# A change to a kernel

A Trainium2 kernel in raw Bass. Each change is traced through the code before it is run; then its result is given, and at the end why.

## The inputs

From the reference program:

~~~python
kernel_name = 'mk_conv_preact_d2_conv_nchw32_r4_a6f6dc'
_drawn_inputs = setup_inputs
def setup_inputs(seed: int=0):
    np.random.seed(seed)
    _w = jnp.asarray
    def _rec_inputs():
        import jax
        import jax.numpy as jnp
        _gk = jax.random.key(seed)
        x = -0.0003482 + 1 * jax.random.normal(jax.random.fold_in(_gk, 1), (16, 32, 48, 48), jnp.float32)
        return x
    x = _rec_inputs()
    def _L0_conv_setup():
        import jax, jax.numpy as jnp
        import numpy as np
        K = 9
        PAD = 4
        N_OUT, C_IN = (32, 32)
        def _gaussian_kernels(weight, k):
            sx, sy = (weight[..., 0], weight[..., 1])
            rad = weight[..., 2] / 180.0 * jnp.pi
            c, s = (jnp.cos(rad), jnp.sin(rad))
            sx2, sy2 = (sx * sx, sy * sy)
            a = c * c * sx2 + s * s * sy2
            b = c * s * (sx2 - sy2)
            d = s * s * sx2 + c * c * sy2
            det = a * d - b * b
            ia, ib, id_ = (d / det, -b / det, a / det)
            ax = jnp.arange(k, dtype=jnp.float32) - k // 2
            xx = ax[None, :]
            yy = ax[:, None]
            q = ia[..., None, None] * (xx * xx) + 2.0 * ib[..., None, None] * (xx * yy) + id_[..., None, None] * (yy * yy)
            ker = jnp.exp(-0.5 * q)
            return ker / jnp.sum(ker, axis=(-2, -1), keepdims=True)
        key = jax.random.key(seed)
        k1, k2, k3, k4, k5 = jax.random.split(key, 5)
        x = jax.random.normal(k1, (16, C_IN, 48, 48), jnp.float32)
        sx = jax.random.uniform(k2, (N_OUT, C_IN), jnp.float32, 0.2, 4.0)
        sy = jax.random.uniform(k3, (N_OUT, C_IN), jnp.float32, 0.2, 4.0)
        th = jax.random.uniform(k4, (N_OUT, C_IN), jnp.float32, 0.0, 2.0 * np.pi)
        weight = jnp.stack([sx, sy, th], axis=-1)
        bias = jax.random.normal(k5, (N_OUT,), jnp.float32) * 0.01
        return {'x': x, 'weight': weight, 'bias': bias}
    _L0_conv_all = _L0_conv_setup()
    _L0_conv_in = {k: v for k, v in _L0_conv_all.items() if k in ('weight', 'bias')}
    del _L0_conv_all
    def _L1_conv_setup():
        import jax, jax.numpy as jnp
        import numpy as np
        key = jax.random.key(seed)
        k1, k2 = jax.random.split(key)
        x = jax.random.normal(k1, (8, 32, 63, 63), dtype=jnp.float32)
        weight = jax.random.normal(k2, (32, 32, 5, 5), dtype=jnp.float32)
        return {'x': x, 'weight': weight}
    _L1_conv_all = _L1_conv_setup()
    _L1_conv_in = {k: v for k, v in _L1_conv_all.items() if k in ('weight',)}
    del _L1_conv_all
    return {'x': x, 'L0_conv_weight': _L0_conv_in['weight'], 'L0_conv_bias': _L0_conv_in['bias'], 'L1_conv_weight': _L1_conv_in['weight']}
def setup_inputs(seed=0):
    import zlib
    import numpy as np
    out = dict(_drawn_inputs(seed))
    spreads = {}
    factors = {'L0_conv_bias': 8.0}
    for name, (base, spread) in spreads.items():
        noise = np.random.default_rng([zlib.crc32(name.encode()), seed]).standard_normal(out[name].shape)
        drawn = base * np.exp(spread * noise) if base else spread * noise
        out[name] = jnp.asarray(drawn.astype(out[name].dtype))
    for name, factor in factors.items():
        out[name] = (out[name] * factor).astype(out[name].dtype)
    return out
~~~

## The kernel

This version passes the check below. Parts that the changes do not touch are left out, as marked.

~~~python
from contextlib import ExitStack
import numpy as np
import concourse.bass as bass
from concourse import mybir
ALU = mybir.AluOpType
ACT = mybir.ActivationFunctionType
AX_X, AX_XY = mybir.AxisListType.X, mybir.AxisListType.XY
F32 = mybir.dt.float32
F16 = mybir.dt.float16
BF16 = mybir.dt.bfloat16
I32 = mybir.dt.int32
P = 128
B, C, H, W = 16, 32, 48, 48
RB = P // C
T = H // RB
IMG = 2
NP = B // IMG
NQ = NP // 2
QI = 2 * IMG
# ... lines 20 to 24 left out
PAD1 = 4
G1 = 3
GROUP_ORDER = (1, 0, 2)
KB1, KB2 = 3, 2
NE = KB1 * RB
NW2 = KB2 * RB
OUTN = 384
# ... lines 32 to 41 left out
OWN = (1, 2, 0, 3, 4)
# ... lines 43 to 50 left out
OUT_FACTORS = (1 / 2, -1 / 2, 1.0, -1.0)
NF = len(OUT_FACTORS)
EPS = 1e-5
ROUND = 12582912.0
ROOT_BITS = float(0x5F3759DF + 6 * 2**23)
TWO_PI = 6.2831850
SMALL = 9
JUNK = C * KB2 * RB * K2 // 2
# ... lines 59 to 65 stand in the diff
    yy = (RB * (e // RB) - e % RB + kr - PAD1).astype(np.float32)
    mask = np.where(np.abs(yy) <= PAD1, 0.0, -1e30).astype(np.float32)
# ... lines 68 to 74 stand in the diff
            return ctx.enter_context(nc.sbuf_tensor(name, shape, dt))
        def sem(name):
            return ctx.enter_context(nc.semaphore(name))
        X = sb("X", [P, NP * PAIR])
# ... lines 79 to 93 left out
        mb = {c: sb(f"mb{c}", [P, OUTN]) for c in (1, 2)}
        ps = {c: sb(f"ps{c}", [P, OUTN]) for c in (1, 2)}
        pd = {c: sb(f"pd{c}", [P, OUTN]) for c in (1, 2)}
        bias_c = {c: sb(f"bias{c}", [P, 1]) for c in (1, 2)}
        warm = sb("warm", [P, 1])
        junk = sb("junk", [P, 2, JUNK], BF16)
        sums = {c: sb(f"sums{c}", [P, 2 * QI]) for c in (1, 2)}
# ... lines 101 to 110 stand in the diff
        rnd = sb("rnd", [P, 2, C])
        rnd2 = sb("rnd2", [P, 2, C])
        frac = sb("frac", [P, 2, C])
        sc = sb("sc", [P, 2, C])
        scq = rnd
        wq = sb("wq", [P, 2, C])
# ... lines 117 to 128 stand in the diff
        stage = sb("stage", [P, C, NW2 * K2])
        g2t = sb("g2t", [P, 4, K2, P])
# ... lines 131 to 136 left out
        banks = ctx.enter_context(nc.psum_tensor("banks", [P, 8, 512], F32))
# ... lines 138 to 140 left out
        x_loaded = [sem(f"x_loaded{n}") for n in range(NP)]
        tab_loaded = sem("tab_loaded")
        prm_loaded = sem("prm_loaded")
        bias_loaded = sem("bias_loaded")
        stage_loaded = sem("stage_loaded")
        z_loaded = [sem(f"z_loaded{b}") for b in range(2)]
        stored = sem("stored")
        pads_zero = sem("pads_zero")
        consts_set = sem("consts_set")
        ones_set = sem("ones_set")
        weights_added = sem("weights_added")
        plain_sums = sem("plain_sums")
        sums_done = {c: sem(f"sums{c}_done") for c in (1, 2)}
        stat_mm = sem("stat_mm")
        stat_read = sem("stat_read")
        small = {c: sem(f"small{c}") for c in (1, 2)}
        first_step_done = sem("first_step_done")
        std_done = {c: sem(f"std{c}_done") for c in (1, 2)}
        norm_done = {c: sem(f"norm{c}_done") for c in (1, 2)}
        parts_done = sem("parts_done")
        s_done = {c: sem(f"s{c}_done") for c in (1, 2)}
        turning = sem("turning")
        turned = {(i, part): sem(f"turned{i}{part}") for i in MIRROR for part in ("h", "l")}
        hi_done = {c: sem(f"hi{c}_done") for c in (1, 2)}
        lo_done = {c: sem(f"lo{c}_done") for c in (1, 2)}
        conv_mm = {c: sem(f"conv{c}_mm") for c in (1, 2)}
        m_read = {c: sem(f"m_read{c}") for c in (1, 2)}
# ... lines 168 to 174 stand in the diff
        wl1_done = sem("wl1_done")
        sums2_ready = sem("sums2_ready")
        ends2_ready = sem("ends2_ready")
        wh2_done = sem("wh2_done")
        wl2_done = sem("wl2_done")
# ... lines 180 to 211 left out
        def slot(j):
            return work[:, SLOT[j] * K1 * P:(SLOT[j] + 1) * K1 * P].rearrange("p (k e) -> p k e", k=K1)
        def weight1(i):
            return block1(0) if i == 0 else slot(i)
        def per_output(v, n):
            return v[:, :].unsqueeze(1).to_broadcast([P, n, C])
        def per_row(v):
# ... lines 219 to 224 stand in the diff
            return stage[:, :, :].rearrange("p o (e j) -> p j e o", j=K2)[:, :, e0:e0 + RB, :]
        def w2_at(i):
# ... lines 227 to 229 left out
        PADDED2 = ((1, 1 + W, 1, 0, W, 1), (0, W2, W2 - 1, 1, 3, 1), (W + 1, W + 3, 1, W - 2, W - 4, -1))
# ... lines 231 to 235 left out
        MARK = {}
        @block.sync
        def _(sp):
            def load(n):
                sp.dma_start(pair(n), dram_pair(x, n)).then_inc(x_loaded[n], 16)
            def shift(n):
                zf, src = Z[n % 2], pair(n)
                sp.wait_ge(out_done[1], 20 * (n // 2 + 1))
                wait(sp, norm_done[2], IMG * (n - 1))
                done = z_loaded[n % 2]
                sp.dma_start(zf[C:P, 0:PAIR], src[0:P - C, :]).then_inc(done, 16)
                sp.dma_start(zf[0:C, ROW:ROW + PAIR], src[P - C:P, :]).then_inc(done, 16)
# ... lines 248 to 252 left out
            def turn(at, i, part, w):
                sp.wait_ge(turning, at + 1)
                for k in range(RB):
                    sp.dma_start(w[1][(RB - 1 - k) * C:(RB - k) * C, i, :],
                                 turn_at[k * C:(k + 1) * C, at % 4, :]).then_inc(turned[i, part], 16)
# ... lines 258 to 267 stand in the diff
                turn(2 * at, i, "h", wh)
                turn(2 * at + 1, i, "l", wl)
            for qd in range(NQ):
# ... lines 271 to 276 left out
            sp.wait_ge(out_done[2], 5 * NP - 1)
            sp.dma_start(tile_rows(dram_pair(out, NP - 1))[:, :, 0:2 * ROW], tile_rows(pair(NP - 1))[:, :, 0:2 * ROW]).then_inc(stored, 16)
            sp.wait_ge(stored, 16 * (NP + 1))
        @block.vector
        def _(dve):
            count = [0]
            def done(ins):
                count[0] += 1
                ins.then_inc(dve_w, 1)
            def stage_end():
                dve.wait_ge(dve_w, count[0])
            tt, ts, stt = nc.vector.tensor_tensor, nc.vector.tensor_scalar, nc.vector.scalar_tensor_tensor
            def angles():
                dve.wait_ge(prm_loaded, 16)
                done(ts(turn[:, 0, :], prm[:, :, 2], 1.0 / 360.0, None, ALU.mult))
                done(ts(turn[:, 1, :], prm[:, :, 2], 1.0 / 360.0, 0.25, ALU.mult, ALU.add))
                stage_end()
                done(ts(rnd[:, :, :], turn[:, :, :], ROUND, None, ALU.add))
                stage_end()
                done(ts(rnd2[:, :, :], rnd[:, :, :], -ROUND, None, ALU.add))
                stage_end()
                done(tt(frac[:, :, :], turn[:, :, :], rnd2[:, :, :], ALU.subtract))
# ... lines 299 to 355 stand in the diff
                dve.wait_ge(exp_done, at + 1)
                at = slice(3 * g, 3 * g + 3)
                done(tt(slot(2)[:, at, :], block1(0)[:, at, :], block1(2)[:, at, :], ALU.add))
# ... lines 359 to 371 stand in the diff
                done(nc.vector.reciprocal(krec[:, :], ksum[:, :]))
                MARK["krec"] = count[0]
            def kernel_scale():
                dve.wait_ge(dve_w, MARK["krec"])
                done(ts(rs[:, :], krec[:, :], W_SCALE, None, ALU.mult))
                MARK["scale1"] = count[0]
# ... lines 378 to 381 left out
            def scaled(v, key, first=0, taps=K1):
                at = slice(first, first + taps)
                dve.wait_ge(dve_w, MARK["scale1"])
# ... lines 385 to 389 left out
            def low_kernel(k):
                i = OWN[k]
                for at, g in enumerate(GROUP_ORDER if k == 0 else (0,)):
                    dve.wait_ge(wh1_done, at + 1 if k == 0 else G1 + k)
                    at = slice(3 * g, 3 * g + 3) if k == 0 else slice(0, K1)
                    tt(wl[1][:, i, :].rearrange("p (k e) -> p k e", k=K1)[:, at, :], weight1(i)[:, at, :],
                       wh[1][:, i, :].rearrange("p (k e) -> p k e", k=K1)[:, at, :], ALU.subtract).then_inc(wl1_done, 1)
# ... lines 397 to 400 left out
            def layer2_scale():
                dve.wait_ge(stat_mm, READS.index("mean") + 1)
                ts(wclamp[:, :], WMEAN, 1e-30, None, ALU.max).then_inc(stat_read, 1)
# ... lines 404 to 412 left out
            def low_layer2():
                dve.wait_ge(sums2_ready, 2)
                dve.wait_ge(ends2_ready, 2)
                for k, i in enumerate(S2):
                    dve.wait_ge(wh2_done, k + 1)
                    stt(wl[2][:, i, :], flat2(g2t[:, i, :, :]), wsc[:, 0:1], wh[2][:, i, :], ALU.mult,
                        ALU.subtract).then_inc(wl2_done, 1)
            def first_stats():
# ... lines 421 to 437 left out
                stt(gof[1][:, :], mean, -1.0, rcp[1][:, :], ALU.mult, ALU.mult).then_inc(small[1], 1)
            def small_stats(c, n):
# ... lines 440 to 446 left out
                stt(msq[c][:, :], mean, -1.0, mean, ALU.mult, ALU.mult).then_inc(small[c], 2)
# ... lines 448 to 450 left out
                ts(vare[c][:, :], var[c][:, :], 0.0, EPS, ALU.max, ALU.add).then_inc(small[c], 1)
# ... lines 452 to 454 left out
                stt(msq[c][:, :], vare[c][:, :], -0.5 / (X_SCALE * X_SCALE), rcp[c][:, :], ALU.mult, ALU.mult).then_inc(small[c], 1)
# ... lines 456 to 458 left out
                stt(gsc[c][:, :], var[c][:, :], 1.5, rcp[c][:, :], ALU.add, ALU.mult).then_inc(small[c], 1)
                dve.wait_ge(small[c], at + 8)
                stt(gof[c][:, :], mean, -1.0, gsc[c][:, :], ALU.mult, ALU.mult).then_inc(small[c], 1)
# ... lines 462 to 476 left out
            def stream1(qd, i):
                wait(dve, hi_done[1], 8 * qd)
                wait(dve, lo_done[1], 8 * qd)
                if i in (1, 2):
                    parts_at(qd, 2)
                    ins = tt(s1_at(i), even("U"), odd("U"), ALU.add if i == 1 else ALU.subtract)
                elif i == 0:
                    parts_at(qd, 5)
                    ins = stt(s1_at(0), even("A"), -5.25, s1_at(0), ALU.mult, ALU.add)
                elif i == 7:
                    parts_at(qd, 6)
                    ins = stt(s1_at(7), odd("B"), -5.25, s1_at(7), ALU.mult, ALU.add)
                elif i in (3, 4):
                    parts_at(qd, 7)
                    ins = stt(s1_at(i), even("U"), 0.5, odd("U"), ALU.mult, ALU.add if i == 3 else ALU.subtract)
                else:
                    parts_at(qd, 8)
                    ins = stt(s1_at(i), odd("A"), 0.5 if i == 5 else -0.5, even("A"), ALU.mult, ALU.add)
                ins.then_inc(s_done[1], 1)
            def ends1(qd):
                wait(dve, hi_done[1], 8 * qd)
                wait(dve, lo_done[1], 8 * qd)
                part(tt(s1_at(0), d1(0), d1(6), ALU.subtract))
                part(tt(s1_at(7), d1(7), d1(1), ALU.subtract))
            def wide1(qd):
                parts_at(qd, 4)
                dve.wait_ge(s_done[1], 8 * qd + 2)
                part(stt(part_two("U"), part_two("B"), 4.0, part_two("A"), ALU.mult, ALU.add))
                dve.wait_ge(s_done[1], 8 * qd + 3)
                parts_at(qd, 7)
                part(stt(part_two("A"), part_two("A"), 4.0, part_two("B"), ALU.mult, ALU.add))
            def low_half(c, n, k):
# ... lines 509 to 512 left out
                tt(lo[c][:, i, :], src, hi[c][:, i, :], ALU.subtract).then_inc(lo_done[c], 1)
            def streams2(n):
                dve.wait_ge(norm_done[2], IMG * (n + 1))
                wait(dve, hi_done[2], 4 * n)
                wait(dve, lo_done[2], 4 * n)
                tt(tiled2(s32_2[:, 1, :]), d2(n, 1), d2(n, 2), ALU.add).then_inc(s_done[2], 1)
                tt(tiled2(s32_2[:, 2, :]), d2(n, 2), d2(n, 1), ALU.subtract).then_inc(s_done[2], 1)
                tt(tiled2(s32_2[:, 0, :]), d2(n, 0), d2(n, 2), ALU.subtract).then_inc(s_done[2], 1)
                tt(tiled2(s32_2[:, 3, :]), d2(n, 1), d2(n, 3), ALU.subtract).then_inc(s_done[2], 1)
# ... lines 522 to 528 stand in the diff
                dve.wait_ge(m_read[1], 3 * qd + g + 1)
                wait(dve, out_done[1], 20 * qd + (0, 6, 14)[g])
                stt(ps[1][:, :], product1(k), f, mb[1][:, :], ALU.mult, ALU.add).then_inc(mid_done[1], 1)
                stt(pd[1][:, :], product1(k), -f, mb[1][:, :], ALU.mult, ALU.add).then_inc(mid_done[1], 1)
            def rows1(qd, g):
                for which, src, factors in ((0, ps, EVEN_ROWS), (1, pd, ODD_ROWS)):
                    dve.wait_ge(mid_done[1], 6 * qd + 2 * g + which + 1)
                    for i in range(3):
                        k = 2 * i + which
                        if g > 0:
                            dve.wait_ge(out_done[1], 20 * qd + 8 if g == 1 else 20 * qd + 8 + 3 * which + i + 1)
                        stt(out1(qd, k), tiled1(src[1][:, :]), factors[g][i], out1(qd, k), ALU.mult, ALU.add).then_inc(out_done[1], 1)
            def end1(qd, k):
                row = 0 if k == 2 else M1 - 1
                dve.wait_ge(conv_mm[1], 8 * qd + k + 1)
                dve.wait_ge(out_done[1], 20 * qd + 6)
                stt(out1(qd, row), tiled1(product1(k)), UNIT, out1(qd, row), ALU.mult, ALU.add).then_inc(out_done[1], 1)
            def middle2(n):
                dve.wait_ge(conv_mm[2], 4 * n + 2)
                dve.wait_ge(m_read[2], n + 1)
                wait(dve, out_done[2], 5 * n)
                stt(ps[2][:, :], product2(n, 1), osc2[:, 0:1], mb[2][:, :], ALU.mult, ALU.add).then_inc(mid_done[2], 1)
                stt(pd[2][:, :], product2(n, 1), osc2[:, 1:2], mb[2][:, :], ALU.mult, ALU.add).then_inc(mid_done[2], 1)
            def rows2(n):
                for k, (src, m) in enumerate(((ps, 1), (pd, 2), (ps, 1))):
                    dve.wait_ge(mid_done[2], 2 * n + m)
                    tt(out2(n, k), out2(n, k), tiled2(src[2][:, :]), ALU.add).then_inc(out_done[2], 1)
            def end2(n, k):
                row = 0 if k == 2 else M2 - 1
                dve.wait_ge(conv_mm[2], 4 * n + k + 1)
                dve.wait_ge(out_done[2], 5 * n + (1 if k == 2 else 3))
                stt(out2(n, row), tiled2(product2(n, k)), osc2[:, k:k + 1], out2(n, row), ALU.mult, ALU.add).then_inc(out_done[2], 1)
            def last_plain_sum(i):
                dve.wait_ge(out_done[1], 20 * NQ)
                dve.wait_ge(stat_mm, READS.index((2, NQ - 2)) + 1)
                nc.vector.tensor_reduce(sums[2][:, i:i + 1], image(2 * NQ - 2 + i // IMG, i % IMG), AX_XY, ALU.add).then_inc(plain_sums, 1)
            def streams1_near(qd):
                outer_sum1(qd)
                inner1(qd)
                near1(qd)
# ... lines 569 to 578 stand in the diff
            def low_halves(c, n, ks):
                for k in ks:
                    low_half(c, n, k)
            def first_quad():
# ... lines 583 to 595 stand in the diff
                inner1(0)
                kernel_scale()
                stream1(0, 1)
                scaled(slot(1), ("weights1", 1), 3, 3)
                scaled(slot(1), ("weights1", 0), 0, 3)
                block_sums(2, 2)
                dve.wait_ge(dve_w, MARK["blocks", 2])
# ... lines 603 to 607 left out
                dve.wait_ge(dve_w, MARK["block1"])
# ... lines 609 to 621 left out
                dve.wait_ge(dve_w, MARK["block2"])
# ... lines 623 to 630 left out
                dve.wait_ge(dve_w, MARK["weights", 3])
# ... lines 632 to 657 left out
            def second_quad():
# ... lines 659 to 670 left out
                rows1(1, 1)
                streams2(1)
                low_halves(2, 1, range(2))
                middle1(1, 2)
                rows1(1, 2)
                low_halves(2, 1, range(2, 4))
# ... lines 677 to 739 stand in the diff
                    last_plain_sum(i)
                middle2(n)
                rows2(n)
                low_halves(2, n + 1, range(2))
                end2(n, 2)
                low_halves(2, n + 1, range(2, 4))
# ... lines 746 to 755 left out
                middle2(n + 2)
                rows2(n + 2)
                low_halves(2, n + 3, range(2))
                end2(n + 2, 2)
                low_halves(2, n + 3, range(2, 4))
                end2(n + 2, 3)
# ... lines 762 to 774 stand in the diff
                if qd > 0:
                    act.wait_ge(stat_mm, READS.index((c, qd - 1)) + 1)
                waste = junk[:, c - 1, 0:T * W].rearrange("p (t x) -> p t x", t=T)
                kinds = ((1, ACT.Square),) if shared else ((0, ACT.Identity), (1, ACT.Square))
                count = len(kinds) * images[0]
                for i in images:
                    n, m = 2 * qd + i // IMG, i % IMG
                    if c == 1:
                        act.wait_ge(x_loaded[n], 16)
                    for kind, function in kinds:
                        wait(act, sums_done[c], 2 * QI * qd + count)
                        col = QI * kind + i
                        nc.scalar.activation(waste, image(n, m), function,
                                             accum_out=sums[c][:, col:col + 1]).then_inc(sums_done[c], 1)
                        count += 1
            def standard_deviation(c, qd):
                act.wait_ge(small[c], SMALL * qd + 4)
                nc.scalar.activation(std[c][:, :], vare[c][:, :], ACT.Sqrt,
                                     scale=1.0 / (X_SCALE * X_SCALE)).then_inc(std_done[c], 1)
            def normalise1(qd, images=range(QI)):
                act.wait_ge(small[1], SMALL * (qd + 1))
                wait(act, s_done[1], 8 * qd)
                act.wait_ge(pads_zero, 2)
                for i in images:
                    h, m = i // IMG, i % IMG
                    for t in range(TILES1):
                        dst = P1[:, TILES1 * h + t, :].rearrange("p (r m x) -> p r m x", m=IMG, x=W)[:, 1 - t:ROWS1 - t, m, :]
                        src = image(2 * qd + h, m)[:, (M1 - 1) * t:(M1 - 1) * t + ROWS1 - 1, :]
                        ins = nc.scalar.activation(dst, src, ACT.Identity, bias=gof[1][:, i:i + 1], scale=gsc[1][:, i:i + 1])
                    ins.then_inc(norm_done[1], 1)
            def normalise2(n):
                qd = n // 2
                act.wait_ge(small[2], SMALL * (qd + 1))
                act.wait_ge(z_loaded[n % 2], ZDMA * 16 * (n // 2 + 1))
                wait(act, s_done[2], 4 * (n - 1))
                for m in range(IMG):
                    i = (n % 2) * IMG + m
                    src = Z[n % 2].rearrange("p (t m x) -> p t m x", m=IMG, x=W)[:, :, m, :]
                    dst = P2[n % 2].rearrange("p (t m x) -> p t m x", m=IMG, x=W2)[:, :, m, :]
                    for d0, d1_, ds_, s0, s1, ss in PADDED2:
                        ins = nc.scalar.activation(dst[:, :, d0:d1_:ds_], src[:, :, s0:s1:ss], ACT.Identity,
                                                   bias=gof[2][:, i:i + 1], scale=gsc[2][:, i:i + 1])
                    ins.then_inc(norm_done[2], 1)
# ... lines 818 to 824 left out
            def high_halves(c, n, ks):
                for k in ks:
                    high_half(c, n, k)
            def read_m1(qd, g):
                k = (0, 4, 6)[g]
                act.wait_ge(conv_mm[1], 8 * qd + k + 1)
                wait(act, mid_done[1], 6 * qd + 2 * g)
                src = banks[:, BANKS1[k], 0:OUTN]
                nc.scalar.activation(mb[1][:, :], src, ACT.Identity, bias=bias_c[1 if g == 0 else 2][:, 0:1],
                                     scale=FIRST1[g]).then_inc(m_read[1], 1)
# ... lines 835 to 844 stand in the diff
                i = OWN[k]
                dst = wh[1][:, i, :].rearrange("p (k e) -> p k e", k=K1)
                if k == 0:
                    for g in groups:
                        act.wait_ge(dve_w, MARK["weights1", g])
                        at = slice(3 * g, 3 * g + 3)
                        nc.scalar.copy(dst[:, at, :], weight1(i)[:, at, :]).then_inc(wh1_done, 1)
                else:
                    act.wait_ge(dve_w, MARK["weights", i])
                    nc.scalar.copy(dst, weight1(i)).then_inc(wh1_done, 1)
            def turn_kernel(at, i, part):
                own = MIRROR[i]
                count = G1 + OWN.index(own)
                act.wait_ge(wh1_done if part is wh else wl1_done, count)
# ... lines 859 to 873 left out
            def high_layer2():
                act.wait_ge(dve_w, MARK["scale2"])
                act.wait_ge(sums2_ready, 2)
                act.wait_ge(ends2_ready, 2)
                for i in S2:
                    nc.scalar.mul(wh[2][:, i, :], flat2(g2t[:, i, :, :]), wsc[:, 0:1]).then_inc(wh2_done, 1)
            act.wait_ge(dve_w, MARK["angle"])
# ... lines 881 to 899 left out
            act.wait_ge(bias_loaded, 16)
# ... lines 901 to 934 left out
            high_halves(2, 1, range(2))
            normalise1(2, range(2, 4))
            high_halves(2, 1, range(2, 4))
            channel_sums(1, 3)
            read_m2(1)
            high_halves(1, 2, range(2))
# ... lines 941 to 972 stand in the diff
            channel_sums(2, NQ - 1, range(2), shared=True)
            high_halves(2, n + 1, range(2, 3))
            channel_sums(2, NQ - 1, range(2, 4), shared=True)
            high_halves(2, n + 1, range(3, 4))
            standard_deviation(2, NQ - 1)
            read_m2(n + 1)
# ... lines 979 to 987 left out
        def _(pool):
            for h in range(2):
                nc.gpsimd.memset(P1[:, TILES1 * h, 0:ROW], 0.0)
# ... lines 991 to 1002 stand in the diff
                at = READS.index(key)
                if at > 0:
                    pe.wait_ge(first_step_done, 1)
                wait(pe, stat_read, at - 1)
            def stats(c, qd):
                shared = c == 2 and qd == NQ - 1
# ... lines 1009 to 1018 left out
            def conv1(qd, k):
                i = S1[k]
                dst = banks[:, BANKS1[k], 0:OUTN].rearrange("p (r x) -> p r x", x=W)
# ... lines 1022 to 1024 left out
                first = (1, 0, 2)
                for part, (wbuf, xbuf) in enumerate(((wh, hi), (wh, lo), (wl, hi))):
# ... lines 1027 to 1030 left out
                    for at, t in enumerate(taps):
                        if qd == 0 and part != 1 and at == 0 and i in MIRROR:
                            pe.wait_ge(turned[i, "h" if part == 0 else "l"], 16 * RB)
                        elif qd == 0 and part != 1 and (at % 3 == 0 if k == 0 else at == 0):
                            done = wh1_done if part == 0 else wl1_done
                            pe.wait_ge(done, at // G1 + 1 if k == 0 else G1 + OWN.index(i))
                        dx = t - PAD1
                        o0, o1 = max(0, -dx), W - max(0, dx)
                        src = xbuf[1][:, i, :].rearrange("p (r x) -> p r x", x=W)
                        ins = nc.tensor.matmul(dst[:, :, o0:o1], wbuf[1][:, i, t * P:(t + 1) * P], src[:, :, o0 + dx:o1 + dx],
                                               start=(part == 0 and at == 0), stop=(part == 2 and at == K1 - 1))
# ... lines 1042 to 1048 stand in the diff
                    if part == 1:
                        pe.wait_ge(lo_done[2], 4 * n + k + 1)
                    src = xbuf[2][:, i, :].rearrange("p (r x) -> p r x", x=W2)
# ... lines 1052 to 1063 left out
            def layer1(qd, k):
                bank = BANKS1[k]
                if bank in held:
                    pe.wait_ge(*held[bank])
# ... lines 1068 to 1074 stand in the diff
                    pe.wait_ge(wh2_done, k + 1)
                    pe.wait_ge(wl2_done, k + 1)
                conv2(n, k)
                held[bank] = READ2[k](n)
            pe.wait_ge(tab_loaded, 16)
# ... lines 1080 to 1112 left out
def kernel(x, L0_conv_weight, L0_conv_bias, L1_conv_weight):
# ... lines 1114 to 1120 left out
    arrays = {
        "x": np.ascontiguousarray(np.asarray(x).reshape(NP, IMG, C, T, RB, W).transpose(4, 2, 0, 3, 1, 5).reshape(P, NP * PAIR)),
        "w0": np.ascontiguousarray(np.tile(np.asarray(L0_conv_weight).transpose(1, 0, 2), (RB, 1, 1))),
        "bias": np.ascontiguousarray(np.tile(np.asarray(L0_conv_bias), RB).reshape(P, 1)),
# ... lines 1125 to 1134 left out
~~~

## The check

Each version is built for the chip and then run in the instruction-level simulator with its race detector on. The run must end, and the outputs must be finite and agree with the reference within bounds. A version can fail by a data race, a semaphore race, a deadlock, NaN or inf, wrong values, a read of memory that it has not written, or a refusal by the build. The simulator fills memory that was never written with NaN and refuses most reads of bytes that still belong to an earlier tile.

## Change 1, to the kernel above

~~~diff
--- before.py
+++ after.py
@@ -59,7 +59,7 @@
 WARMING = 13
 ZDMA = 6
 BANKS1 = (0, 1, 2, 3, 4, 0, 1, 5)
-BANKS2 = ((6, 2, 3, 0), (1, 4, 5, 6))
+BANKS2 = ((6, 2, 3, 0), (1, 4, 5, 6)) * 3 + ((2, 3, 0, 1), (4, 5, 6, 2))
 def table_constants():
     kr = np.arange(P)[:, None] // C
     e = np.arange(NE)[None, :]
@@ -68,7 +68,8 @@
     grp = (np.arange(P) % C) // (C // GROUPS)
     gm = (grp[:, None] == grp[None, :]).astype(np.float32) / np.float32(N_GROUP)
     fac = np.tile(np.array(OUT_FACTORS) / (X_SCALE * W_SCALE), (P, 1))
-    return np.concatenate([yy, yy * yy, mask, gm, fac], axis=1).astype(np.float32)
+    squares = np.tile(np.arange(1, PAD1 + 1) ** 2, (P, 1))
+    return np.concatenate([yy, yy * yy, mask, gm, fac, squares], axis=1).astype(np.float32)
 def build(nc, x, w0, bias, w1, tables, out):
     with ExitStack() as ctx:
         def sb(name, shape, dt=F32):
@@ -101,10 +102,11 @@
         mom = {c: sb(f"mom{c}", [P, 2, QI]) for c in (1, 2)}
         msq, var, vare, std, rcp, gsc, gof = ({c: sb(f"{k}{c}", [P, QI]) for c in (1, 2)}
                                               for k in ("msq", "var", "vare", "std", "rcp", "gsc", "gof"))
-        tab = sb("tab", [P, 3 * NE + P + NF])
+        tab = sb("tab", [P, 3 * NE + P + NF + PAD1])
         yy_t, yy2_t, mask_t = (tab[:, i * NE:(i + 1) * NE] for i in range(3))
         group_t = tab[:, 3 * NE:3 * NE + P]
-        factor_t = tab[:, 3 * NE + P:]
+        factor_t = tab[:, 3 * NE + P:3 * NE + P + NF]
+        squares_t = tab[:, 3 * NE + P + NF:]
         osc2 = sb("osc2", [P, NF])
         prm = sb("prm", [P, C, 3])
         turn = sb("turn", [P, 2, C])
@@ -117,12 +119,9 @@
         q = sb("q", [P, 16, C])
         bt = s32_1[:, 4, :].rearrange("p (e o) -> p e o", o=C)
         ca = s32_1[:, 0:4, :]
-        def ca_rows(k):
-            return ca[:, k - 1, :].rearrange("p (e o) -> p e o", o=C)
-        ak = sb("ak", [P, 4, C])
+        ak = sb("ak", [P, PAD1, C])
         arg = sb("arg", [P, K1, NE * C])
         ker = arg
-        ksg = sb("ksg", [P, G1, C])
         ksum = sb("ksum", [P, C])
         krec = sb("krec", [P, C])
         rs = sb("rs", [P, C])
@@ -168,7 +167,6 @@
         mid_done = {c: sem(f"mid{c}_done") for c in (1, 2)}
         out_done = {c: sem(f"out{c}_done") for c in (1, 2)}
         dve_w = sem("dve_w")
-        exponents_pool = sem("exponents_pool")
         sin_done = sem("sin_done")
         exp_done = sem("exp_done")
         wh1_done = sem("wh1_done")
@@ -219,6 +217,7 @@
             return v.unsqueeze(2).to_broadcast([P, NE, C])
         def per_chan(v):
             return v.unsqueeze(1).to_broadcast([P, NE, C])
+        twice = slot(4)[:, 0:G1, :]
         centre = arg[:, PAD1, :].rearrange("p (e o) -> p e o", o=C)
         def block2(b):
             e0 = (KB2 - 1 - b) * RB
@@ -258,10 +257,10 @@
             def store(n):
                 sp.wait_ge(out_done[2], 5 * (n + 1))
                 sp.dma_start(dram_pair(out, n), pair(n)).then_inc(stored, 16)
+            sp.dma_start(prm[:, :, :], w0).then_inc(prm_loaded, 16)
             load(0)
             load(1)
             sp.dma_start(stage[:, :, :], w1).then_inc(stage_loaded, 16)
-            sp.dma_start(bias_c[1][:, :], bias).then_inc(bias_loaded, 16)
             for n in range(2, NP):
                 load(n)
             for at, i in enumerate(MIRROR):
@@ -299,57 +298,50 @@
                 MARK["angle"] = count[0]
             def covariance():
                 mul = ALU.mult
-                done(tt(wq[:, 0, :], prm[:, :, 0], prm[:, :, 0], mul))
-                done(tt(wq[:, 1, :], prm[:, :, 1], prm[:, :, 1], mul))
+                done(tt(wq[:, :, :], prm[:, :, 0:2].rearrange("p o a -> p a o"), prm[:, :, 0:2].rearrange("p o a -> p a o"), mul))
+                stage_end()
+                done(tt(q[:, 5, :], wq[:, 0, :], wq[:, 1, :], ALU.subtract))
                 dve.wait_ge(sin_done, 1)
                 done(tt(scq[:, :, :], sc[:, :, :], sc[:, :, :], mul))
                 done(tt(q[:, 0, :], sc[:, 0, :], sc[:, 1, :], mul))
                 stage_end()
-                done(tt(q[:, 1, :], scq[:, 1, :], wq[:, 0, :], mul))
-                done(tt(q[:, 2, :], scq[:, 0, :], wq[:, 1, :], mul))
-                done(tt(q[:, 3, :], scq[:, 0, :], wq[:, 0, :], mul))
-                done(tt(q[:, 4, :], scq[:, 1, :], wq[:, 1, :], mul))
-                done(tt(q[:, 5, :], wq[:, 0, :], wq[:, 1, :], ALU.subtract))
-                stage_end()
-                done(tt(q[:, 6, :], q[:, 1, :], q[:, 2, :], ALU.add))
-                done(tt(q[:, 7, :], q[:, 3, :], q[:, 4, :], ALU.add))
+                done(tt(q[:, 1:5, :].rearrange("p (a b) o -> p a b o", a=2), wq[:, :, :].unsqueeze(2).to_broadcast([P, 2, 2, C]),
+                        scq[:, :, :].unsqueeze(1).to_broadcast([P, 2, 2, C]), mul))
                 done(tt(q[:, 8, :], q[:, 0, :], q[:, 5, :], mul))
                 stage_end()
+                done(tt(q[:, 6:8, :], q[:, 2:0:-1, :], q[:, 3:5, :], ALU.add))
+                done(tt(q[:, 10, :], q[:, 8, :], q[:, 8, :], mul))
+                stage_end()
                 done(tt(q[:, 9, :], q[:, 6, :], q[:, 7, :], mul))
-                done(tt(q[:, 10, :], q[:, 8, :], q[:, 8, :], mul))
                 stage_end()
                 done(tt(q[:, 11, :], q[:, 9, :], q[:, 10, :], ALU.subtract))
                 stage_end()
                 done(nc.vector.reciprocal(q[:, 12, :], q[:, 11, :]))
                 stage_end()
-                done(stt(q[:, 13, :], q[:, 7, :], -0.5, q[:, 12, :], mul, mul))
-                done(tt(q[:, 14, :], q[:, 8, :], q[:, 12, :], mul))
-                done(stt(q[:, 15, :], q[:, 6, :], -0.5, q[:, 12, :], mul, mul))
-                stage_end()
-                MARK["quadratic"] = count[0]
+                done(stt(q[:, 13:15, :], q[:, 6:8, :], -0.5, q[:, 12, :].unsqueeze(1).to_broadcast([P, 2, C]), mul, mul))
+                done(tt(q[:, 15, :], q[:, 8, :], q[:, 12, :], mul))
+                stage_end()
             def exponent_parts():
                 mul = ALU.mult
                 dve.wait_ge(tab_loaded, 16)
-                done(tt(centre, per_row(yy2_t), per_chan(q[:, 15, :]), mul))
-                for k in range(1, 5):
-                    done(ts(ak[:, k - 1, :], q[:, 13, :], float(k * k), None, mul))
+                done(tt(centre, per_row(yy2_t), per_chan(q[:, 13, :]), mul))
+                done(tt(ak[:, :, :], squares_t.unsqueeze(2).to_broadcast([P, PAD1, C]),
+                        q[:, 14, :].unsqueeze(1).to_broadcast([P, PAD1, C]), mul))
                 stage_end()
                 done(tt(centre, centre, per_row(mask_t), ALU.add))
-                stage_end()
-                MARK["centre"] = count[0]
-                for k in (3, 2, 1):
-                    done(tt(ca_rows(k), centre, per_chan(ak[:, k - 1, :]), ALU.add))
-                    MARK["offset", k] = count[0]
+                done(tt(bt[:, :, :], per_row(yy_t), per_chan(q[:, 15, :]), mul))
+                stage_end()
+            def offsets(first, last):
+                n = last - first + 1
+                at = slice(first - 1, last)
+                done(tt(ca[:, at, :].rearrange("p k (e o) -> p k e o", o=C), centre.unsqueeze(1).to_broadcast([P, n, NE, C]),
+                        ak[:, at, :].unsqueeze(2).to_broadcast([P, n, NE, C]), ALU.add))
+                stage_end()
             def exponents(g):
                 btf = bt[:, :, :].rearrange("p e o -> p (e o)")
                 for t in range(3 * g, 3 * g + 3):
                     k = t - PAD1
                     if k != 0:
-                        if abs(k) == PAD1:
-                            dve.wait_ge(exponents_pool, 2)
-                        else:
-                            dve.wait_ge(exponents_pool, 1)
-                            dve.wait_ge(dve_w, MARK["offset", abs(k)])
                         done(stt(arg[:, t, :], btf, float(k), ca[:, abs(k) - 1, :], ALU.mult, ALU.add))
                 MARK["exponents", g] = count[0]
             def block_sums(g, at):
@@ -359,13 +351,11 @@
                 stage_end()
                 done(tt(slot(1)[:, at, :], slot(2)[:, at, :], block1(1)[:, at, :], ALU.add))
                 MARK["blocks", g] = count[0]
-            def tap_sums(g):
-                dve.wait_ge(dve_w, MARK["blocks", g])
-                at = slice(3 * g, 3 * g + 3)
-                done(nc.vector.tensor_reduce(ksg[:, g, :], slot(1)[:, at, :].rearrange("p k (r o) -> p o (k r)", o=C), AX_X, ALU.add))
             def kernel_sum():
-                stage_end()
-                done(stt(ksum[:, :], ksg[:, 0, :], 2.0, ksg[:, 1, :], ALU.mult, ALU.add))
+                dve.wait_ge(dve_w, MARK["blocks", 0])
+                done(stt(twice, slot(1)[:, 0:3, :], 2.0, slot(1)[:, 3:6, :], ALU.mult, ALU.add))
+                stage_end()
+                done(nc.vector.tensor_reduce(ksum[:, :], twice.rearrange("p k (r o) -> p o (k r)", o=C), AX_X, ALU.add))
                 MARK["ksum"] = count[0]
             def kernel_reciprocal():
                 dve.wait_ge(dve_w, MARK["ksum"])
@@ -522,7 +512,7 @@
             def product1(k):
                 return banks[:, BANKS1[k], 0:OUTN]
             def product2(n, k):
-                return banks[:, BANKS2[n % 2][k], 0:OUTN]
+                return banks[:, BANKS2[n][k], 0:OUTN]
             def middle1(qd, g):
                 k, f = (1, 5, 7)[g], FIRST1[g]
                 dve.wait_ge(conv_mm[1], 8 * qd + k + 1)
@@ -569,10 +559,11 @@
                 stream1(qd, 1)
                 stream1(qd, 2)
                 far1(qd)
-            def streams1_far(qd):
+            def streams1_ends(qd):
                 ends1(qd)
                 stream1(qd, 0)
                 stream1(qd, 7)
+            def streams1_wide(qd):
                 wide1(qd)
                 for i in (3, 4, 5, 6):
                     stream1(qd, i)
@@ -583,13 +574,14 @@
                 angles()
                 covariance()
                 exponent_parts()
+                offsets(1, 1)
                 exponents(1)
+                offsets(2, PAD1)
                 exponents(0)
                 first_stats()
                 exponents(2)
                 for at, g in enumerate((1, 0)):
                     block_sums(g, at)
-                    tap_sums(g)
                 kernel_sum()
                 outer_sum1(0)
                 kernel_reciprocal()
@@ -677,63 +669,62 @@
                 evict2(0)
                 streams1_near(2)
                 low_halves(1, 2, range(2))
-                ends1(2)
-                stream1(2, 0)
-                stream1(2, 7)
+                streams1_ends(2)
                 low_halves(1, 2, range(2, 4))
                 middle2(1)
                 rows2(1)
-                wide1(2)
-                for i in (3, 4, 5, 6):
-                    stream1(2, i)
+                small_stats(1, 3)
+                streams1_wide(2)
                 low_halves(1, 2, range(4, 8))
                 end2(1, 2)
                 end2(1, 3)
-                small_stats(1, 3)
             def evict2(n):
                 middle2(n)
                 rows2(n)
                 end2(n, 2)
                 end2(n, 3)
-            def layer2_pairs(qd):
-                a, b = 2 * qd - 4, 2 * qd - 3
-                middle2(a)
-                rows2(a)
-                low_halves(2, b, range(2))
-                end2(a, 2)
-                low_halves(2, b, range(2, 4))
-                end2(a, 3)
-                middle2(b)
-                rows2(b)
-                end2(b, 2)
-                end2(b, 3)
-            def step(qd):
-                a, b = 2 * qd - 4, 2 * qd - 3
-                if qd > 2:
-                    layer2_pairs(qd)
-                small_stats(2, qd - 1)
-                if qd + 1 < NQ:
-                    streams1_near(qd + 1)
-                middle1(qd, 0)
-                rows1(qd, 0)
-                streams2(a + 2)
-                low_halves(2, a + 2, range(4))
-                if qd + 1 < NQ:
-                    low_halves(1, qd + 1, range(2))
-                end1(qd, 2)
-                end1(qd, 3)
-                if qd + 1 < NQ:
-                    streams1_far(qd + 1)
-                    low_halves(1, qd + 1, range(2, 4))
-                middle1(qd, 1)
-                rows1(qd, 1)
-                streams2(b + 2)
-                if qd + 1 < NQ:
-                    low_halves(1, qd + 1, range(4, 6))
-                middle1(qd, 2)
-                rows1(qd, 2)
-                if qd + 1 < NQ:
-                    low_halves(1, qd + 1, range(6, 8))
+            def third_quad():
+                small_stats(2, 1)
+                middle1(2, 0)
+                rows1(2, 0)
+                end1(2, 2)
+                end1(2, 3)
+                streams2(2)
+                low_halves(2, 2, range(4))
+                middle1(2, 1)
+                rows1(2, 1)
+                streams1_near(3)
+                low_halves(1, 3, range(2))
+                streams2(3)
+                middle1(2, 2)
+                rows1(2, 2)
+                low_halves(2, 3, range(2))
+                middle2(2)
+                rows2(2)
+                low_halves(2, 3, range(2, 4))
+                end2(2, 2)
+                end2(2, 3)
+            def fourth_quad():
+                streams1_ends(3)
+                low_halves(1, 3, range(2, 4))
+                middle2(3)
+                rows2(3)
+                streams1_wide(3)
+                low_halves(1, 3, range(4, 8))
+                end2(3, 2)
+                end2(3, 3)
+                small_stats(2, 2)
+                middle1(3, 0)
+                rows1(3, 0)
+                streams2(4)
+                low_halves(2, 4, range(4))
+                end1(3, 2)
+                end1(3, 3)
+                middle1(3, 1)
+                rows1(3, 1)
+                streams2(5)
+                middle1(3, 2)
+                rows1(3, 2)
             def last_steps():
                 n = 2 * NQ - 4
                 for i in range(QI):
@@ -762,13 +753,13 @@
                 evict2(n + 3)
             first_quad()
             second_quad()
-            for qd in range(2, NQ):
-                step(qd)
+            third_quad()
+            fourth_quad()
             last_steps()
         @block.scalar
         def _(act):
-            act.dma_start(prm[:, :, :], w0).then_inc(prm_loaded, 16)
             act.dma_start(tab[:, :], tables).then_inc(tab_loaded, 16)
+            act.dma_start(bias_c[1][:, :], bias).then_inc(bias_loaded, 16)
             def channel_sums(c, qd, images=range(QI), shared=False):
                 if c == 2:
                     act.wait_ge(out_done[1], 20 * (qd + 1))
@@ -835,10 +826,9 @@
             def read_m2(n):
                 act.wait_ge(conv_mm[2], 4 * n + 1)
                 wait(act, mid_done[2], 2 * n)
-                nc.scalar.activation(mb[2][:, :], banks[:, BANKS2[n % 2][0], 0:OUTN], ACT.Identity,
+                nc.scalar.activation(mb[2][:, :], banks[:, BANKS2[n][0], 0:OUTN], ACT.Identity,
                                      bias=bias_c[2][:, 0:1], scale=osc2[:, 0:1]).then_inc(m_read[2], 1)
             def kernel_exponentials(g):
-                act.wait_ge(exponents_pool, 2)
                 act.wait_ge(dve_w, MARK["exponents", g])
                 nc.scalar.activation(ker[:, 3 * g:3 * g + 3, :], arg[:, 3 * g:3 * g + 3, :], ACT.Exp).then_inc(exp_done, 1)
             def high_kernel(k, groups=GROUP_ORDER):
@@ -941,32 +931,32 @@
             channel_sums(2, 1, range(2))
             high_halves(1, 2, range(2, 4))
             channel_sums(2, 1, range(2, 4))
+            standard_deviation(1, 3)
             high_halves(1, 2, range(4, 8))
-            standard_deviation(1, 3)
-            for qd in range(2, NQ):
-                a, b = 2 * qd - 4, 2 * qd - 3
-                if qd > 2:
-                    read_m2(a)
-                    high_halves(2, b, range(4))
-                    read_m2(b)
-                    channel_sums(2, qd - 1)
-                standard_deviation(2, qd - 1)
-                read_m1(qd, 0)
-                if qd + 1 < NQ:
-                    normalise1(qd + 1)
-                normalise2(a + 2)
-                high_halves(2, a + 2, range(4))
-                if qd + 1 < NQ:
-                    high_halves(1, qd + 1, range(2))
-                normalise2(b + 2)
-                if qd + 1 < NQ:
-                    high_halves(1, qd + 1, range(2, 4))
-                read_m1(qd, 1)
-                if qd + 1 < NQ:
-                    high_halves(1, qd + 1, range(4, 6))
-                read_m1(qd, 2)
-                if qd + 1 < NQ:
-                    high_halves(1, qd + 1, range(6, 8))
+            read_m1(2, 0)
+            normalise1(3, range(2))
+            standard_deviation(2, 1)
+            normalise2(2)
+            high_halves(2, 2, range(4))
+            normalise1(3, range(2, 4))
+            read_m1(2, 1)
+            normalise2(3)
+            high_halves(1, 3, range(2))
+            read_m1(2, 2)
+            read_m2(2)
+            high_halves(2, 3, range(4))
+            channel_sums(2, 2, range(2))
+            high_halves(1, 3, range(2, 4))
+            read_m2(3)
+            channel_sums(2, 2, range(2, 4))
+            high_halves(1, 3, range(4, 8))
+            read_m1(3, 0)
+            standard_deviation(2, 2)
+            normalise2(4)
+            high_halves(2, 4, range(4))
+            normalise2(5)
+            read_m1(3, 1)
+            read_m1(3, 2)
             n = 2 * NQ - 4
             read_m2(n)
             high_halves(2, n + 1, range(2))
@@ -991,12 +981,6 @@
                 nc.gpsimd.memset(P1[:, TILES1 * h + 1, (ROWS1 - 1) * ROW:], 0.0).then_inc(pads_zero, 1)
             nc.gpsimd.memset(bias_c[2][:, :], 0.0).then_inc(consts_set, 1)
             nc.gpsimd.memset(ones[:, :], 1.0 / P).then_inc(ones_set, 1)
-            tt = nc.gpsimd.tensor_tensor
-            pool.wait_ge(tab_loaded, 16)
-            pool.wait_ge(dve_w, MARK["quadratic"])
-            tt(bt[:, :, :], per_row(yy_t), per_chan(q[:, 14, :]), ALU.mult).then_inc(exponents_pool, 1)
-            pool.wait_ge(dve_w, MARK["centre"])
-            tt(ca_rows(4), centre, per_chan(ak[:, 3, :]), ALU.add).then_inc(exponents_pool, 1)
         @block.tensor
         def _(pe):
             def bank7(key):
@@ -1042,7 +1026,7 @@
                 ins.then_inc(conv_mm[1], 1)
             def conv2(n, k):
                 i = S2[k]
-                dst = banks[:, BANKS2[n % 2][k], 0:OUTN].rearrange("p (r x) -> p r x", x=W)
+                dst = banks[:, BANKS2[n][k], 0:OUTN].rearrange("p (r x) -> p r x", x=W)
                 for part, (wbuf, xbuf) in enumerate(((wh, hi), (wh, lo), (wl, hi))):
                     if part == 0:
                         pe.wait_ge(hi_done[2], 4 * n + k + 1)
@@ -1068,7 +1052,7 @@
                 conv1(qd, k)
                 held[bank] = READ1[k](qd)
             def layer2(n, k):
-                bank = BANKS2[n % 2][k]
+                bank = BANKS2[n][k]
                 if bank in held:
                     pe.wait_ge(*held[bank])
                 if n == 0:
~~~

### Trace

1. Diff, in order.
 - BANKS2 becomes eight rows (n = 0..7); rows 6 and 7 move to banks 2,3,0,1 and 4,5,6,2.
 - `table_constants` appends `squares` (4 columns); `tab` grows by PAD1 and `factor_t` is bounded.
 - `ca_rows`, `ksg` and `exponents_pool` go; `twice` becomes a view of slot 4.
 - The prm load moves to the sync queue, the bias load to the scalar queue.
 - `covariance` is rewritten with fused operands over q[1:5], q[6:8], q[13:15].
 - `exponent_parts` now also writes `bt`; `offsets` is new; `exponents` loses its waits.
 - `tap_sums` goes; `kernel_sum` uses `twice`.
 - `first_quad` interleaves `offsets` with `exponents`; later quads are written out on DVE and ACT.
 - `kernel_exponentials` loses its wait on `exponents_pool`; GpSimd loses two adds and its waits.
 - `product2`, `read_m2`, `conv2` and `layer2` index BANKS2[n].

2. BANKS2. NP = 16/2 = 8, and 2 × 3 + 2 = 8 rows, so n = 7 indexes the last row. The reader (`product2`, `read_m2`), the writer (`conv2`) and the guard (`layer2`) use the same index. A new tenant of a bank waits on `held[bank]`, keyed by bank number, so the moved rows wait on whoever read that bank last. The PE issue order and READ2 are left out; nothing printed contradicts the guard.

3. Table. Columns are 3·12 + 128 + 4 + 4 = 172. `factor_t` is 164:168 and `squares_t` 168:172; the concatenation is yy, yy², mask, gm, fac, squares, each 12, 12, 12, 128, 4, 4. The order matches. The DRAM declaration is left out. `exponent_parts` waits `tab_loaded` 16 before reading `squares_t`.

4. Covariance values. Does fusing permute anything? q[1:5] viewed as (a b) is wq[a]·scq[b]: q1 = sx²s², q2 = sx²c², q3 = sy²s², q4 = sy²c². `q[:, 2:0:-1, :]` yields q2, q1; added to q3, q4 it gives q6 = c²sx² + s²sy² = a and q7 = s²sx² + c²sy² = d. q8 = cs(sx² − sy²) = b, with q5 and q0 finished by earlier `stage_end` calls. q9 − q10 = ad − b². q13 = −a/2det belongs to yy², and `centre` uses q13 with `yy2_t`. q14 = −d/2det belongs to xx², and `ak` uses q14 with the squares. q15 = b/det belongs to xy, and `bt` uses it with `yy_t`. All agree with the reference formula.

5. Waits inside covariance. q[1:5] needs wq and scq, both before a `stage_end`; q6:8 needs q1:5, a `stage_end` stands between; q9 and q10 are separated from q11 by another; q12 precedes q13:15 by another. The negative step has a counterpart in PADDED2's `W - 2, W - 4, -1`. Operands are SBUF float32 with at most three free dimensions, the form `block2` also returns. Values and same-engine order close.

6. `offsets`, shapes. For (1, 1): n = 1, at = 0:1, output [P,1,12,32]. For (2, 4): n = 3, at = 1:4, output [P,3,12,32], `centre` broadcast over k, `ak` over e. Row k−1 of `ca` receives centre + ak[k−1], which `exponents` reads as `ca[:, abs(k) - 1, :]`. Each call ends in `stage_end`, so the removed DVE waits on the offset marks are covered for DVE's own reads. `bt` is now DVE's, finished by the `stage_end` at the end of `exponent_parts`.

7. Lifetime of `centre`. The question: does anything overwrite `centre` before `offsets(2, PAD1)` has read it? `centre = arg[:, PAD1, :]`, so it is arg[:, 4, :]. `ker = arg`, so the exponential runs in place. `kernel_exponentials(g)` for g = 1 reads arg[:, 3:6] and writes ker[:, 3:6], index 4 among them: the bytes of `centre`.
 
 DVE's new order is `offsets(1, 1)`, `exponents(1)`, `offsets(2, PAD1)`, `exponents(0)`. `exponents(1)` loops t = 3, 4, 5, that is k = −1, 0, 1; k = 0 is skipped, so two counts are added, and MARK["exponents", 1] = N. `offsets(2, PAD1)` then issues one tensor_tensor as count N + 1; its in0 is `centre`, read three times over 384 columns.

 ACT's gate is `act.wait_ge(dve_w, MARK["exponents", g])`, satisfied at N. Count N + 1 is not required. The activation for g = 1 may therefore write arg[:, 4] while DVE reads it. DVE has no wait of its own that would make ACT hold back.

8. Did the removed code hold this order? In the earlier version all three DVE offsets were issued in `exponent_parts`, before `exponents(1)`, so their counts lay below N; GpSimd's read of `centre` for k = 4 was covered by `act.wait_ge(exponents_pool, 2)`. Both protections are gone for k = 2, 3, 4.

9. Is group 1 really exponentiated early on ACT? `block_sums` with (g, at) = (1, 0) waits `exp_done` at 1 and reads arg group 1, so the first exponential is group 1; GROUP_ORDER = (1, 0, 2) agrees. The lines between MARK["angle"] and the bias wait on ACT are left out, so a wait there cannot be excluded by sight. The printed function itself stops at N, and the lines from 881 to 899 are unaltered by the change. The Trainium skill's architecture page states that engines run in parallel and synchronise only through semaphores, and that unsynchronised access to the same memory is a hazard. Here N precedes the read and no later semaphore links it to the ACT write. Two engines touch arg[:, 4, :], one writing, with nothing ordering them.

10. Effect on time. The offsets instruction covers 1152 columns directly behind `exponents(1)`, while ACT becomes free to start upon the same count. The overlap is close to real time, and a late read would also pick up exp(centre). The detector needs only the missing order.

11. `twice`. slot(4)[:, 0:3, :] is written from slot(1)[0:3]·2 + slot(1)[3:6], after MARK["blocks", 0], which is the later of the two block marks; a `stage_end` follows before the reduce. The (k r) merge has steps 128 and 32 with r = 4, so it is uniform. Sum = 2·taps(0..2) plus taps(3..5), as before. Slot 4's later writer stands in left-out lines.

12. Loads. prm goes first on sync and `angles` waits `prm_loaded` 16; bias keeps `bias_loaded` 16. GpSimd's two adds and their only waiters (`exponents_pool` in DVE and ACT) leave together, so no wait is orphaned.

13. Later quads, middle trip qd = 2. DVE `small_stats(1, 3)` moves ahead of `streams1_wide(2)`, and ACT's `standard_deviation(1, 3)` moves ahead of `high_halves(1, 2, range(4, 8))`. ACT `normalise1(3)` waits `s_done[1]` 24, which DVE reaches in `streams1_wide(2)`, issued before `third_quad`. `read_m2(2)` precedes DVE `middle2(2)`, needing m_read 3 against n + 1 = 3. `channel_sums(2, 2)` waits out_done[1] 60, reached by `rows1(2, 2)` before `middle2(2)`. No cycle appears in the printed lines.

14. Weighing. The unordered pair of step 7 sits in the first phase of the kernel and holds on every schedule, ahead of anything in the later quads. Wrong values could follow from the same overlap, but the race detector should meet the access first. The forecast is a data race between the ACT exponential of group 1 writing arg[:, 4, :] and the DVE offsets read of `centre`; the only reservation is the unseen ACT lines before the first exponential.

Verdict before the run: it fails with a data race (chance of passing: 6 in 100).

### Result

The version failed with a data race.

~~~text
RaceCondition: Single-core race (core 0)
WRITE(arg) without proper synchronization with prior op READ(arg) which is DVE instruction #26, but this WRITE is only synchronized with DVE instructions through #25.
Prior Instruction I-215 : DVE TensorTensor out=[dt.float32@s32_1_set+384:[[3072, 128], [1, 1152]]] in=[dt.float32@arg_set+1536:[[3456, 128], [0, 3], [1, 384]], dt.float32@ak_set+32:[[128, 128], [32, 3], [0, 12], [1, 32]]] op=AluOpType.add  update:S[dve_w]++1
Current Instruction I-1225 : ACT Activation wait:S[dve_w]>=25 out=[dt.float32@arg_set+1152:[[3456, 128], [1, 1152]]] in=[dt.float32@arg_set+1152:[[3456, 128], [1, 1152]], 0, 1, 0] func=ActivationFunctionType.Exp  update:S[exp_done]++1
~~~

## Trying a fix

Step 7 found it: its N is 25 and `offsets(2, PAD1)` is DVE #26, reading `arg` at 1536, `centre`, inside the exponential's write from 1152. ACT must wait for 26; moving `MARK["exponents", 1]` behind that read supplies it without reordering DVE.

~~~diff
--- before.py
+++ after.py
@@ -578,4 +578,5 @@
                 exponents(1)
                 offsets(2, PAD1)
+                MARK["exponents", 1] = count[0]
                 exponents(0)
                 first_stats()
~~~

With the mark at 26, ACT's first exponential follows both writes of `exponents(1)` and the read of `centre`. Groups 0 and 2 have later marks already. DVE waits for nothing new before count 26, so no cycle arises, and no instruction or byte is added. The remaining risk is a second fault hidden behind this one, in the rewritten later quads or in slot 4's reuse, where the tensor engine's order and slot layout are not printed. Chance of passing: 82 in 100.

The patched version passed the check.

The pass confirms that the one added line supplies the missing order. It cures the fault: the Exp of group 1 now follows the last read of `centre` and waits for nothing beyond it. Taps 3 and 5 wait too, since one activation covers the group. The hidden second fault that the forecast allowed for did not appear; the patched version was not run on a chip.

## Why change 1 failed

The rule is that a wait for a count, by itself, orders only what lies at or below that count. The architecture page of the Trainium skill supplies the ground: engines run in parallel and synchronise only through semaphores.

Before the change, every DVE offset was issued ahead of `exponents(1)`, and `exponents_pool` covered GpSimd's read.

A chip could be harmed: the add streams 1152 columns and can pick up exp(centre) in later rows of `ca`. How often is not known.

The trace in hindsight. The forecast was right, and steps 7 and 8, which decided it, hold. One detail of steps 1 and 12 is false: of the two GpSimd operations that were removed, only the one into `ca_rows(4)` is an add, and the one into `bt` is `ALU.mult`; the forecast does not rest on it.

Step 9 rested partly on left-out lines, both the ACT lines ahead of the first exponential and the definition of `block1`. The message settles the first, since the Exp carries only the wait on `dve_w` and the checker credits ACT with nothing later on DVE. Steps 2, 11 and 13 leaned on unseen READ2, PE order, the later writer of slot 4 or the `wait` helper; the patched version, with those lines untouched, passed the check. The trace named no second fault.

To carry over. When a read of a buffer is moved behind an instruction whose count another engine waits on, and that engine then overwrites the same bytes, check that this wait or some other order covers the last read, not only the producer of its input.
